# A change to a kernel

A Trainium2 kernel in Tile for eight cores. Each change is traced through the code before it is run; then its result is given, and at the end why.

## The inputs

From the reference program:

~~~python
kernel_name = 'mk_sandwich_d1_jaxref_r8_11794c'
~~~

The reference program's inputs, by name, type and shape, before any split over the cores:

~~~text
L0_attn_x: bfloat16 [8, 1024, 128]
L0_attn_Wq: bfloat16 [128, 128]
L0_attn_Wk: bfloat16 [128, 128]
L0_attn_Wv: bfloat16 [128, 128]
L0_attn_Wo: bfloat16 [128, 128]
L0_attn_bo: bfloat16 [128]
L0_attn_ln_g: bfloat16 [128]
L0_attn_ln_b: bfloat16 [128]
L0_attn_q_gamma: bfloat16 [64]
L0_attn_k_gamma: bfloat16 [64]
L0_ffn_W_up: bfloat16 [64, 1024]
L0_ffn_A_up: bfloat16 [64, 64, 32]
L0_ffn_B_up: bfloat16 [64, 64, 32]
L0_ffn_scale_up: bfloat16 [1]
L0_ffn_bias_up: bfloat16 [4096]
L0_ffn_W_down: bfloat16 [64, 4096]
L0_ffn_A_down: bfloat16 [64, 32, 64]
L0_ffn_B_down: bfloat16 [64, 32, 64]
L0_ffn_scale_down: bfloat16 [1]
L0_ffn_bias_down: bfloat16 [1024]
~~~

## The kernel

This version passes the check below.

~~~python
import math
from concourse import mybir
F = mybir.dt.float32
R = mybir.dt.float32r
H = mybir.dt.float16
B = mybir.dt.bfloat16
I32 = mybir.dt.int32
U32 = mybir.dt.uint32
AF = mybir.ActivationFunctionType
ALU = mybir.AluOpType
AX = mybir.AxisListType
ENG = mybir.EngineType
def input_shard_spec():
    return {"L0_attn_x": (("core_a", "core_b", "hbm"), None, None)}
def col(ap):
    return ap.rearrange("(p o) -> p o", o=1)
def row(ap):
    return ap.rearrange("(o p) -> o p", o=1)
def flat(ap):
    n = len(ap.shape) - 1
    names = " ".join("abcdef"[:n])
    return ap.rearrange("p %s -> p (%s)" % (names, names)) if n > 1 else ap
def kernel(tc, ins, outs):
    nc = tc.nc
    I = {k.replace("L0_attn_", "").replace("L0_ffn_", "f_"): v for k, v in ins.items()}
    with tc.sbuf_pool(name="sb", bufs=1) as sb, tc.psum_pool(name="ps", bufs=8) as psp, \
            tc.sbuf_pool(name="rot", bufs=3) as rot:
        with tc.manual_schedule(engines={ENG.PE, ENG.Activation, ENG.DVE, ENG.SP}):
            with tc.manual_schedule(engines={ENG.Pool}):
                exchange = body(tc, nc, I, outs[0], sb, psp, rot)
            exchange()
def body(tc, nc, I, out, sb, psp, rot):
    V, A, G, PE, SP = nc.vector, nc.scalar, nc.gpsimd, nc.tensor, nc.sync
    TAGS = {}
    for n, group in enumerate((("rawu", "every0"), ("rawd", "every1"), ("va", "x1h"), ("wds", "t0"), ("tabu", "abd"), ("wdn", "Bg", "vd"), ("Ag", "Bgd"), ("xs", "y"),
                               ("xT", "oT0"), ("qb", "oT1"), ("rq", "xl"), ("kT", "x1"), ("qT", "hilo"), ("wup", "xh"),
                               ("x", "XT"))):
        for g in group:
            TAGS[g] = "tag%d" % n
    def S(name, shape, dt):
        return sb.tile(shape, dt, name=name, tag=TAGS.get(name, name))
    def PS():
        return psp.tile([128, 512], F, name="pa", tag="pa")
    def ROT(name, shape, dt):
        return rot.tile(shape, dt, name=name, tag="p")
    x = S("x", [128, 8, 128], B)
    SP.dma_start(out=x[:], in_=I["x"][0].rearrange("(t r) c -> t r c", r=8))
    wqkv = S("wqkv", [128, 3, 128], B)
    for n, w in enumerate(("Wq", "Wk", "Wv")):
        A.dma_start(out=wqkv[:, n], in_=I[w][:, :])
    A.preload_act_table_set("natural_log_exp_and_others")
    lngb = S("lngb", [128, 2], B)
    SP.dma_start(out=lngb[:, 0:1], in_=col(I["ln_g"][:]))
    SP.dma_start(out=lngb[:, 1:2], in_=col(I["ln_b"][:]))
    gq = S("gq", [128, 2], B)
    for h in range(2):
        SP.dma_start(out=gq[64 * h:64 * h + 64, 0:1], in_=col(I["q_gamma"][:]))
        SP.dma_start(out=gq[64 * h:64 * h + 64, 1:2], in_=col(I["k_gamma"][:]))
    wo = S("wo", [128, 128], B)
    SP.dma_start(out=wo[:], in_=I["Wo"][:, :])
    bo = S("bo", [65, 128], B)
    SP.dma_start(out=bo[64:65, :], in_=row(I["bo"][:]))
    wup = S("wup", [64, 1024], B)
    SP.dma_start(out=wup[:], in_=I["f_W_up"][:, :])
    rawu = S("rawu", [128, 2, 2048], B)
    rawd = S("rawd", [128, 2, 2048], B)
    raw = {}
    wdn = S("wdn", [64, 4096], B)
    for n, nm in enumerate(("A_up", "B_up", "B_down", "A_down")):
        rw = rawd if n > 1 else rawu
        for h in range(2):
            SP.dma_start(out=rw[64 * h:64 * h + 64, n % 2], in_=I["f_" + nm].rearrange("e a b -> e (a b)"))
        raw[nm] = rw[:, n % 2]
        if n == 1:
            SP.dma_start(out=wdn[:], in_=I["f_W_down"][:, :])
    bup = S("bup", [128, 2, 64], B)
    for h in range(4):
        SP.dma_start(out=bup[64 * (h // 2):64 * (h // 2) + 64, h % 2], in_=I["f_bias_up"].rearrange("(o p) -> o p", o=64))
    bdn = S("bdn", [128, 2, 32], B)
    G.memset(bdn[:], 0.0)
    for h in range(2):
        SP.dma_start(out=bdn[0:32, h], in_=I["f_bias_down"].rearrange("(o p) -> o p", o=32))
    scl = S("scl", [128, 2], B)
    SP.dma_start(out=scl[:, 0:1], in_=row(I["f_scale_up"][:]).to_broadcast([128, 1]))
    SP.dma_start(out=scl[:, 1:2], in_=row(I["f_scale_down"][:]).to_broadcast([128, 1]))
    warm_in = S("warm_in", [128, 512], B)
    V.memset(warm_in[:], 0.0)
    idf = S("idf", [128, 128], F)
    G.memset(idf[:], 0.0)
    G.affine_select(out=idf[:], in_=idf[:], compare_op=ALU.not_equal, fill=1.0, base=0, pattern=[[-1, 128]], channel_multiplier=1)
    io = S("io", [128, 128], F)
    G.iota(io[:], pattern=[[1, 128]], base=0, channel_multiplier=0, allow_small_or_imprecise_dtypes=True)
    eps = S("eps", [128, 4], F)
    for n, v in enumerate((1e-10, 1e-18, math.log(8.0), 1e-5)):
        V.memset(eps[:, n:n + 1], v)
    bone = S("bone", [128, 128], R)
    V.memset(bone[:].bitcast(F), 0.0)
    for h in range(2):
        V.memset(bone[64 * h:64 * h + 64, 64 * h:64 * h + 64].bitcast(F), 1.0)
    woa = S("woa", [65, 2, 130], R)
    V.memset(woa[:].bitcast(F), 0.0)
    V.memset(woa[64:65, :, 128:129].bitcast(F), 1.0)
    bvz = S("bvz", [128, 65], F)
    V.memset(bvz[:], 0.0)
    lbd = S("lbd", [128, 2, 64], F)
    V.memset(lbd[:], 0.0)
    va = S("va", [128, 8, 2, 66], R)
    V.memset(va[:, :, :, 64:65].bitcast(F), 1.0)
    idr = S("idr", [128, 128], R)
    V.tensor_copy(idr[:], idf[:])
    idb = S("idb", [128, 128], B)
    V.tensor_copy(idb[:], idf[:])
    idh = S("idh", [128, 128], H)
    foldf = S("foldf", [128, 64], F)
    foldb = S("foldb", [128, 32], H)
    folda = S("folda", [128, 2, 16], H)
    offs = S("offs", [128, 2], F)
    def warm(n):
        w = PS()
        for _ in range(n):
            PE.matmul(w[:, 0:512], lhsT=warm_in[:, 0:128], rhs=warm_in[:], start=True, stop=True)
    warm(7)
    tabu = S("tabu", [128, 2, 64, 2, 32], B)
    G.memset(flat(tabu[:]).bitcast(F), 0.0)
    wdT = S("wdT", [128, 64, 2, 64], B)
    G.memset(flat(wdT[:]).bitcast(F), 0.0)
    xc = S("xc", [128, 8, 128], F)
    tabd = S("tabd", [128, 2, 32, 2, 64], B)
    xbd = S("xbd", [128, 64, 4, 32], H)
    tab = {"A_up": tabu[:, 0], "B_up": tabu[:, 1], "B_down": tabd[:, 0], "A_down": tabd[:, 1]}
    def tab_copy(e, nm):
        na = 64 if nm.endswith("up") else 32
        for h in range(2):
            e.tensor_copy(tab[nm][64 * h:64 * h + 64, :, h, :], raw[nm][64 * h:64 * h + 64, :].rearrange("p (a b) -> p a b", a=na))
    mu = S("mu", [128, 8], F)
    var = S("var", [128, 8], F)
    tmp8 = S("tmp8", [128, 8], F)
    st = S("st", [128, 8, 6], F)
    s = S("s", [128, 8], F)
    nms = S("nms", [128, 8], F)
    def stats(st, mu, var, tmp):
        V.tensor_tensor(tmp, st[:, :, 1], st[:, :, 4], op=ALU.subtract)
        V.tensor_tensor(var, st[:, :, 2], st[:, :, 5], op=ALU.add)
        V.scalar_tensor_tensor(tmp, tmp, 32.0, tmp, ALU.mult, ALU.mult)
        V.tensor_tensor(mu, st[:, :, 1], st[:, :, 4], op=ALU.add)
        V.tensor_tensor(var, var, tmp, op=ALU.add)
        V.tensor_scalar(mu, mu, 0.5, None, ALU.mult)
    gcol = S("gcol", [128, 1], F)
    V.tensor_copy(gcol[:], lngb[:, 0:1])
    wt = PS()
    wtb = wt[:].bitcast(B)
    for n in range(3):
        PE.transpose(wtb[:, 128 * n:128 * n + 128], wqkv[:, n], idb[:])
    wT = S("wT", [128, 3, 128], R)
    A.activation(flat(wT[:]), wtb[:, 0:384], AF.Identity, scale=gcol[:])
    wTb = S("wTb", [128, 3, 128], B)
    A.copy(flat(wTb[:]), wtb[:, 0:384])
    bqk = PS()
    for n in range(3):
        PE.matmul(bqk[:, n:n + 1], lhsT=wTb[:, n], rhs=lngb[:, 1:2], start=True, stop=True)
    warm(3)
    for r in range(8):
        V.bn_stats(st[:, r], x[:, r])
    stats(st[:], mu[:], var[:], tmp8[:])
    A.activation(s[:], var[:], AF.Ln, scale=(1.0 + 1e-5) / 128.0, bias=eps[:, 0:1])
    A.activation(s[:], s[:], AF.Exp, scale=-0.5)
    bias = S("bias", [128, 3], F)
    V.tensor_copy(bias[:], bqk[:, 0:3])
    gam = S("gam", [128, 1], F)
    V.tensor_tensor(gam[:], gq[:, 0:1], gq[:, 1:2], op=ALU.mult)
    V.scalar_tensor_tensor(nms[:], mu[:], -1.0, s[:], ALU.mult, ALU.mult)
    xs = S("xs", [128, 8, 128], R)
    for r in (0, 3, 1, 6, 2, 7, 4, 5):
        if r in (3, 6, 7):
            A.activation(xs[:, r], x[:, r], AF.Identity, scale=s[:, r:r + 1], bias=nms[:, r:r + 1])
        else:
            V.tensor_scalar(xs[:, r], x[:, r], mu[:, r:r + 1], s[:, r:r + 1], ALU.subtract, ALU.mult)
    V.tensor_copy(idh[:], idf[:])
    V.tensor_tensor(foldf[:], idf[:, 0:64], idf[:, 64:128], op=ALU.add)
    V.tensor_tensor(foldb[:], foldf[:, 0:32], foldf[:, 32:64], op=ALU.add)
    f3 = foldf[:].rearrange("p (u t g) -> p u t g", u=2, t=2)
    V.tensor_tensor(folda[:], f3[:, :, 0], f3[:, :, 1], op=ALU.add)
    V.tensor_reduce(offs[:, 0:1], foldf[:, 32:64], axis=AX.X, op=ALU.add)
    V.tensor_reduce(offs[:, 1:2], f3[:, :, 1], axis=AX.XY, op=ALU.add)
    V.tensor_scalar(offs[:], offs[:], 64.0, None, ALU.mult)
    hc = [slice(0, 512), slice(512, 1024)]
    xT = S("xT", [128, 1024], R)
    for c in range(2):
        xtp = PS()
        for r in range(4):
            PE.transpose(xtp[:, 128 * r:128 * r + 128].bitcast(R), xs[:, 4 * c + r], idr[:])
        (A.copy if c == 0 else V.tensor_copy)(xT[:, hc[c]], xtp[:])
    qsq = ROT("qsq", [128, 1024], R)
    ksq = ROT("ksq", [128, 1024], R)
    kT = S("kT", [128, 1024], R)
    qb = S("qb", [128, 1024], F)
    rq = S("rq", [128, 1024], F)
    sclf = S("sclf", [128, 2], F)
    qT = S("qT", [128, 1024], R)
    kp, qp, vp = [], [], []
    for c in range(2):
        for lst, w in ((kp, 1), (qp, 0)):
            t = PS()
            PE.matmul(t[:], lhsT=wT[:, w], rhs=xT[:, hc[c]], start=True, stop=True)
            lst.append(t)
    for c in range(2):
        t = PS()
        for r in range(4):
            q = 4 * c + r
            PE.matmul(t[:, 128 * r:128 * r + 128], lhsT=xT[:, 128 * q:128 * q + 128], rhs=wT[:, 2], start=True, stop=True)
        vp.append(t)
    A.activation(ksq[:, hc[0]], kp[0][:], AF.Square, bias=bias[:, 1:2])
    V.tensor_scalar(qb[:, hc[0]], qp[0][:], bias[:, 0:1], None, ALU.add)
    A.activation(qsq[:, hc[0]], qb[:, hc[0]], AF.Square)
    V.tensor_scalar(kT[:, hc[0]], kp[0][:], bias[:, 1:2], gam[:], ALU.add, ALU.mult)
    A.activation(ksq[:, hc[1]], kp[1][:], AF.Square, bias=bias[:, 1:2])
    V.tensor_scalar(kT[:, hc[1]], kp[1][:], bias[:, 1:2], gam[:], ALU.add, ALU.mult)
    nk, nq = PS(), PS()
    bcol = bone[:].rearrange("p (h d) -> p h d", h=2)[:, :, 0]
    for r in range(4):
        PE.matmul(nk[:, 2 * r:2 * r + 2], lhsT=ksq[:, 128 * r:128 * r + 128], rhs=bcol, start=True, stop=True)
    PE.matmul(nq[:], lhsT=bone[:], rhs=qsq[:, hc[0]], start=True, stop=True)
    for r in range(4, 8):
        PE.matmul(nk[:, 2 * r:2 * r + 2], lhsT=ksq[:, 128 * r:128 * r + 128], rhs=bcol, start=True, stop=True)
    warm(3)
    rk = S("rk", [128, 16], F)
    A.activation(rq[:, hc[0]], nq[:], AF.Ln, bias=eps[:, 1:2])
    V.tensor_scalar(rk[:], nk[:, 0:16], 64e-16, None, ALU.max)
    A.activation(rq[:, hc[0]], rq[:, hc[0]], AF.Exp, scale=-0.5)
    A.activation(rk[:], rk[:], AF.Ln)
    V.scalar_tensor_tensor(qT[:, hc[0]], rq[:, hc[0]], 1.25e7, qb[:, hc[0]], ALU.min, ALU.mult)
    A.activation(rk[:], rk[:], AF.Exp, scale=-0.5, bias=eps[:, 2:3])
    V.tensor_scalar(qb[:, hc[1]], qp[1][:], bias[:, 0:1], None, ALU.add)
    for c in range(2):
        V.tensor_copy(va[:, 4 * c:4 * c + 4, :, 0:64], vp[c][:].rearrange("p (r h d) -> p r h d", r=4, h=2))
    V.tensor_copy(sclf[:], scl[:])
    tab_copy(G, "A_up")
    G.tensor_tensor(qsq[:, hc[1]], qb[:, hc[1]], qb[:, hc[1]], op=ALU.mult)
    tab_copy(G, "B_up")
    for r in range(8):
        G.tensor_scalar(xc[:, r], x[:, r], mu[:, r:r + 1], None, ALU.subtract)
    G.memset(flat(xbd[:]).bitcast(F), 0.0)
    G.memset(flat(tabd[:]).bitcast(F), 0.0)
    for nm in ("A_down", "B_down"):
        tab_copy(G, nm)
    wupT = S("wupT", [128, 8, 64], B)
    woc = S("woc", [64, 2, 128], F)
    wos = S("wos", [64, 2], F)
    woT = S("woT", [128, 128], F)
    bof = S("bof", [65, 129], F)
    wds = S("wds", [128, 32, 64], B)
    hold = {}
    def f_q1():
        nq1 = PS()
        PE.matmul(nq1[:], lhsT=bone[:], rhs=qsq[:, hc[1]], start=True, stop=True)
        A.activation(rq[:, hc[1]], nq1[:], AF.Ln, bias=eps[:, 1:2])
        A.activation(rq[:, hc[1]], rq[:, hc[1]], AF.Exp, scale=-0.5)
        V.scalar_tensor_tensor(qT[:, hc[1]], rq[:, hc[1]], 1.25e7, qb[:, hc[1]], ALU.min, ALU.mult)
    def f_wo_pe():
        w = hold["w"] = PS()
        wb = w[:].bitcast(B)
        for h in range(2):
            PE.transpose(wb[0:64, 128 * h:128 * h + 128], wo[:, 64 * h:64 * h + 64], idb[:])
        PE.transpose(wb[:, 256:384], wo[:], idb[:])
        for r in range(8):
            PE.transpose(wb[:, 384 + 64 * r:448 + 64 * r], wup[:, 128 * r:128 * r + 128], idb[0:64, 0:64])
    def f_wo_dve():
        wb = hold["w"][:].bitcast(B)
        V.tensor_copy(flat(woc[:]), wb[0:64, 0:256])
        V.tensor_copy(woT[:], wb[:, 256:384])
        V.tensor_reduce(wos[:], woc[:], axis=AX.X, op=ALU.add)
        V.tensor_copy(flat(wupT[:]), wb[:, 384:896])
        V.tensor_scalar(wos[:], wos[:], 1.0 / 128, None, ALU.mult)
        V.tensor_copy(bvz[:, 64:65], bias[:, 2:3])
        for h in range(2):
            V.tensor_scalar(woa[0:64, h, 0:128], woc[:, h], wos[:, h:h + 1], None, ALU.subtract)
    def f_bo():
        w = PS()
        PE.matmul(w[0:65, 0:128], lhsT=bvz[:], rhs=woT[:], start=True, stop=True)
        V.tensor_tensor(bof[64:65, 0:128], w[64:65, 0:128], bo[64:65, :], op=ALU.add)
        V.tensor_reduce(bof[64:65, 128:129], bof[64:65, 0:128], axis=AX.X, op=ALU.add)
        V.tensor_scalar(bof[64:65, 128:129], bof[64:65, 128:129], 1.0 / 128, None, ALU.mult)
        V.tensor_scalar(woa[64:65, 0, 0:128], bof[64:65, 0:128], bof[64:65, 128:129], None, ALU.subtract)
    def f_wd_pe(c):
        w = PS()
        wb = w[:].bitcast(B)
        for o in range(16):
            PE.transpose(wb[:, 64 * o:64 * o + 64], wdn[:, 128 * (16 * c + o):128 * (16 * c + o) + 128], idb[0:64, 0:64])
        V.tensor_copy(flat(wds[:, 16 * c:16 * c + 16]), wb[:, 0:1024])
    def f_wd_place():
        wd4 = wdT[:].rearrange("p (c two) h e -> p c two h e", two=2)
        for h in range(2):
            for o2 in range(2):
                V.tensor_copy(wd4[64 * h:64 * h + 64, :, o2, h, :], wds[64 * o2:64 * o2 + 64])
    oT = [S("oT%d" % g, [65, 2, 512], R) for g in range(2)]
    den = S("den", [128, 8, 2], F)
    at = S("at", [128, 8, 128], F)
    t0 = S("t0", [128, 8, 128], F)
    ssa = S("ssa", [128, 8], F)
    ss1 = S("ss1", [128, 8], F)
    rsa = S("rsa", [128, 8], F)
    rs1 = S("rs1", [128, 8], F)
    junk = S("junk", [128, 8, 128], H)
    x1c = S("x1c", [128, 8, 128], F)
    x1 = S("x1", [128, 8, 128], F)
    xh = S("xh", [128, 1024], H)
    xl = S("xl", [128, 1024], H)
    XT = S("XT", [128, 32, 32], H)
    hilo = S("hilo", [128, 2, 1024], H)
    acc = {}
    def c_evac(g, e0, e1):
        for h, e in enumerate((e0, e1)):
            (A.copy if e is A else V.tensor_copy)(oT[g][:, h], acc[g, h][0:65, :])
    def c_proj(q):
        yp = PS()
        y3 = yp[:, 0:260].rearrange("p (h c) -> p h c", h=2)
        for h in range(2):
            PE.matmul(y3[:, h, :], lhsT=oT[q // 4][:, h, 128 * (q % 4):128 * (q % 4) + 128], rhs=woa[:, h, :], start=True, stop=True)
        return y3
    def square(e, q, src, acc_out):
        if e is A:
            A.activation(junk[:, q], src[:, q], AF.Square, accum_out=acc_out[:, q:q + 1])
        else:
            V.scalar_tensor_tensor(junk[:, q], src[:, q], 1.0, src[:, q], ALU.mult, ALU.mult, accum_out=acc_out[:, q:q + 1])
    def c_rec(q, y3):
        V.reciprocal(den[:, q, :], y3[:, :, 128])
    def c_t0(e, q, y3):
        if e is A:
            A.activation(t0[:, q], y3[:, 0, 0:128], AF.Identity, scale=den[:, q, 0:1])
        else:
            V.tensor_scalar(t0[:, q], y3[:, 0, 0:128], den[:, q, 0:1], None, ALU.mult)
    def c_at(q, y3):
        V.scalar_tensor_tensor(at[:, q], y3[:, 1, 0:128], den[:, q, 1:2], t0[:, q], ALU.mult, ALU.add)
    def c_rs(g, dst, src):
        gs = slice(4 * g, 4 * g + 4)
        A.activation(dst[:, gs], src[:, gs], AF.Ln, scale=1.0 / 128, bias=eps[:, 3:4])
        A.activation(dst[:, gs], dst[:, gs], AF.Exp, scale=-0.5)
    def c_x1c(q):
        V.scalar_tensor_tensor(x1c[:, q], at[:, q], rsa[:, q:q + 1], xc[:, q], ALU.mult, ALU.add)
    def c_hi(e, q):
        if e is A:
            A.activation(xh[:, 128 * q:128 * q + 128], x1c[:, q], AF.Identity, scale=rs1[:, q:q + 1])
        else:
            e.tensor_scalar(xh[:, 128 * q:128 * q + 128], x1c[:, q], rs1[:, q:q + 1], None, ALU.mult)
    def c_lo(e, q):
        e.scalar_tensor_tensor(xl[:, 128 * q:128 * q + 128], x1c[:, q], rs1[:, q:q + 1], xh[:, 128 * q:128 * q + 128], ALU.mult, ALU.subtract)
    def c_xt(g):
        gs = slice(512 * g, 512 * g + 512)
        V.transpose(XT[:].rearrange("p g i -> p i g")[:, 16 * g:16 * g + 16, :], xh[:, gs].rearrange("p (i j) -> p i j", i=16))
    def c_xbd(g):
        for tb in range(4):
            for t2 in range(2):
                for k2 in range(2):
                    q = 2 * t2 + k2
                    G.tensor_copy(xbd[32 * q:32 * q + 32, 16 * tb:16 * tb + 16, q, 16 * g:16 * g + 16], XT[32 * tb:32 * tb + 32, 16 * t2:16 * t2 + 16, 16 * g:16 * g + 16])
    def c_tr(g):
        gs = slice(512 * g, 512 * g + 512)
        for w, src in enumerate((xh, xl)):
            tph = PS()[:].bitcast(H)
            for r in range(4):
                q = 4 * g + r
                PE.transpose(tph[:, 128 * r:128 * r + 128], src[:, 128 * q:128 * q + 128], idh[:])
            V.tensor_copy(hilo[:, w, gs], tph[:, 0:512])
    def c_logits(g, lg):
        for w in range(2):
            for r in range(4):
                q = 4 * g + r
                PE.matmul(lg[:, 0:64], lhsT=hilo[:, w, 128 * q:128 * q + 128], rhs=wupT[:, q], start=(g == 0 and w == 0 and r == 0), stop=(g == 1 and w == 1 and r == 3))
    def f_proj0(r2):
        hold["y"] = [c_proj(2 * r2), c_proj(2 * r2 + 1)]
    def f_comb0(r2):
        qs = list(zip((2 * r2, 2 * r2 + 1), hold["y"]))
        for q, y3 in qs:
            c_rec(q, y3)
        for q, y3 in qs:
            c_t0(V, q, y3)
        for q, y3 in qs:
            c_at(q, y3)
        for q, y3 in qs:
            square(V, q, at, ssa)
    def f_x1c():
        c_rs(0, rsa, ssa)
        for q in range(4):
            c_x1c(q)
        for q in range(4):
            square(V, q, x1c, ss1)
    fill = {(0, 0): [f_q1], (0, 1): [f_wo_pe, f_wo_dve], (0, 3): [f_bo], (0, 4): [lambda: f_wd_pe(0)], (0, 5): [lambda: f_wd_pe(1)],
            (0, 6): [f_wd_place],
            (1, 0): [lambda: c_evac(0, V, V)], (1, 2): [lambda: f_proj0(0), lambda: f_comb0(0)], (1, 4): [lambda: f_proj0(1), lambda: f_comb0(1)],
            (1, 6): [f_x1c]}
    def av(g, kt, p):
        for h in range(2):
            PE.matmul(acc[g, h][0:65, :], lhsT=va[:, kt, h, 0:65], rhs=p[:, h], start=(kt == 0), stop=(kt == 7))
    prev = None
    for g in range(2):
        for kt in range(8):
            sps = [PS(), PS()]
            for h in range(2):
                hs = slice(64 * h, 64 * h + 64)
                PE.matmul(sps[h][:], lhsT=kT[hs, 128 * kt:128 * kt + 128], rhs=qT[hs, hc[g]], start=True, stop=True)
            p = ROT("p", [128, 2, 512], R)
            for h in range(2):
                A.activation(p[:, h], sps[h][:], AF.Exp, scale=rk[:, 2 * kt + h:2 * kt + h + 1])
            if prev is not None:
                if prev[1] == 0:
                    for h in range(2):
                        acc[prev[0], h] = PS()
                av(*prev)
            prev = (g, kt, p)
            for f in fill.get((g, kt), ()):
                f()
    av(*prev)
    c_evac(1, V, A)
    c_rs(0, rs1, ss1)
    ys = {q: c_proj(q) for q in range(4, 8)}
    warm(3)
    for q in range(4):
        c_hi(G, q)
    for q in range(4, 8):
        c_rec(q, ys[q])
    for q in range(4, 8):
        c_t0(A, q, ys[q])
        c_at(q, ys[q])
        if q < 7:
            square(A, q, at, ssa)
    square(V, 7, at, ssa)
    c_rs(1, rsa, ssa)
    for q in range(4):
        c_lo(V, q)
    c_tr(0)
    warm(3)
    for q in range(4, 8):
        c_x1c(q)
        if q < 7:
            square(A, q, x1c, ss1)
    square(V, 7, x1c, ss1)
    lg = PS()
    c_logits(0, lg)
    warm(4)
    c_rs(1, rs1, ss1)
    c_xt(0)
    c_hi(V, 4)
    for q in (5, 6, 7):
        c_hi(A, q)
    for q in range(4, 8):
        c_lo(V, q)
    c_tr(1)
    A.preload_act_table_set("gelu_and_others")
    c_logits(1, lg)
    warm(4)
    c_xbd(0)
    def top2(lgp, nm, sc, ps):
        mx = S("mx" + nm, [128, 8], F)
        ix = S("ix" + nm, [128, 8], U32)
        ixf = S("ixf" + nm, [128, 2], F)
        d = S("d" + nm, [128, 1], F)
        pr = S("pr" + nm, [128, 2], F)
        V.max(mx[ps], lgp)
        V.tensor_tensor(d[ps], mx[ps, 0:1], mx[ps, 1:2], op=ALU.subtract)
        A.activation(d[ps], d[ps], AF.Tanh, scale=0.5)
        V.max_index(ix[ps], mx[ps], lgp)
        V.tensor_copy(ixf[ps], ix[ps, 0:2])
        def probs():
            V.tensor_scalar(pr[ps, 0:1], d[ps], 0.5, 0.5, ALU.mult, ALU.add)
            V.tensor_scalar(pr[ps, 1:2], d[ps], -0.5, 0.5, ALU.mult, ALU.add)
            V.tensor_scalar(pr[ps], pr[ps], sc[ps], None, ALU.mult)
            return pr
        return ixf, probs
    al = slice(0, 128)
    ixu, probs = top2(lg[:, 0:64], "u", sclf[:, 0:1], al)
    ohu = S("ohu", [128, 2, 64], H)
    ohs = S("ohs", [128, 2, 64], H)
    for k in range(2):
        V.tensor_scalar(ohu[:, k], io[:, 0:64], ixu[:, k:k + 1], None, ALU.is_equal)
    oT2 = S("oT2", [128, 2, 128], H)
    def up_oh(n, src):
        otp = PS()
        otph = otp[:].bitcast(H)
        PE.transpose(otph[:, 0:128], flat(src[:]), idh[:])
        if n == 0:
            A.copy(oT2[:, n], otph[:, 0:128])
        else:
            V.tensor_copy(oT2[:, n], otph[:, 0:128])
    up_oh(0, ohu)
    c_xt(1)
    c_xbd(1)
    pru = probs()
    for k in range(2):
        V.tensor_scalar(ohs[:, k], ohu[:, k], pru[:, k:k + 1], None, ALU.mult)
    cnt = [0]
    def evac(d_, s_, e=None):
        cnt[0] += 1
        if e is A or (e is None and cnt[0] % 2):
            A.copy(d_, s_)
        else:
            V.tensor_copy(d_, s_)
    Ag = S("Ag", [128, 64, 64], H)
    Bg = S("Bg", [128, 64, 64], H)
    def gather_up(nm, n, dst, c):
        gp = PS()
        g3 = gp[:].rearrange("p (a g) -> p a g", g=64)
        oh = oT2[:, n].rearrange("p (h t g) -> p h t g", h=4, t=2)
        for a in range(8):
            for t2 in range(2):
                PE.matmul(g3[64 * t2:64 * t2 + 64, a, :], lhsT=flat(tab[nm][:, 8 * c + a]), rhs=oh[:, :, t2, :], start=True, stop=True)
        evac(dst[:, 8 * c:8 * c + 8, :], g3)
    gather_up("A_up", 0, Ag, 0)
    up_oh(1, ohs)
    for c in range(1, 8):
        gather_up("A_up", 0, Ag, c)
    for c in range(8):
        gather_up("B_up", 1, Bg, c)
    for r in range(8):
        G.tensor_scalar(x1[:, r], x1c[:, r], mu[:, r:r + 1], None, ALU.add)
    x1h = S("x1h", [128, 2, 4, 128], F)
    for hf in range(2):
        for rh in range(2):
            SP.dma_start(out=x1h[64 * rh:64 * rh + 64, hf], in_=x1[64 * hf:64 * hf + 64, 4 * rh:4 * rh + 4])
    ht = S("ht", [128, 2, 32, 64], H)
    wsb = S("wsb", [128, 64, 64], H)
    def up_w(hf, c2, u, e):
        wpp = PS()
        w3 = wpp[:].rearrange("p (g q) -> p g q", q=64)
        g0 = 32 * hf + 16 * u + 8 * c2
        for g in range(8):
            PE.matmul(w3[:, g, :], lhsT=flat(xbd[:, g0 + g]), rhs=Bg[:, :, g0 + g], start=True, stop=True)
        evac(flat(wsb[:, g0:g0 + 8, :]), wpp[:], e)
    def up_y(hf, c2):
        y3 = []
        for t2 in range(2):
            rs = slice(64 * t2, 64 * t2 + 64)
            y3.append(PS()[:].rearrange("p (g o) -> p g o", o=64))
            PE.matmul(y3[t2], lhsT=flat(bup[rs]), rhs=idb[rs, 64 * t2:64 * t2 + 64].unsqueeze(1).to_broadcast([64, 8, 64]), start=True, stop=False, skip_group_check=True)
        for g in range(8):
            for u in range(2):
                gi = 32 * hf + 16 * u + 8 * c2 + g
                for t2 in range(2):
                    rs = slice(64 * t2, 64 * t2 + 64)
                    PE.matmul(y3[t2][64 * u:64 * u + 64, g, :], lhsT=wsb[rs, gi, :], rhs=Ag[rs, :, gi], start=False, stop=True, skip_group_check=True)
        for t2 in range(2):
            g0 = 16 * hf + 8 * c2
            A.activation(ht[:, t2, g0:g0 + 8, :], y3[t2], AF.Gelu)
    ixo = S("ixo", [128, 4], F)
    ohd = S("ohd", [128, 4, 128], H)
    oTd = S("oTd", [128, 2, 2, 64], H)
    def dn_logits(hf):
        lgp = PS()
        for o in range(64):
            PE.matmul(lgp[:, 0:32], lhsT=flat(wdT[:, o]), rhs=ht[:, :, 16 * hf:16 * hf + 16, o], start=(o == 0), stop=(o == 63))
        return lgp
    def dn_fold(hf, lgp):
        for t2 in range(2):
            V.tensor_copy(lbd[64 * t2:64 * t2 + 64, hf, 32 * t2:32 * t2 + 32], lgp[64 * t2:64 * t2 + 64, 0:32])
        lg2 = PS()
        ps = slice(64 * hf, 64 * hf + 64)
        PE.matmul(lg2[ps, 0:64], lhsT=lbd[:, hf], rhs=foldf[:], start=True, stop=True)
        return lg2
    def dn_top(hf, lg2):
        ps = slice(64 * hf, 64 * hf + 64)
        ixd, probs = top2(lg2[ps, 0:64], "d%d" % hf, sclf[:, 1:2], ps)
        for w in (1, 0):
            V.tensor_scalar(ixo[ps, 2 * w:2 * w + 2], ixd[ps], offs[ps, w:w + 1], None, ALU.add)
        for k in range(2):
            V.tensor_scalar(ohd[ps, 2 + k], io[ps], ixo[ps, 2 + k:3 + k], None, ALU.is_equal)
        prd = probs()
        for k in range(2):
            V.tensor_scalar(ohd[ps, k], io[ps], ixo[ps, k:k + 1], prd[ps, k:k + 1], ALU.is_equal, ALU.mult)
    def dn_oh(hf):
        ps = slice(64 * hf, 64 * hf + 64)
        op = PS()
        for w in (2, 3, 0, 1):
            rhs = foldb[ps, :] if w < 2 else folda[ps].rearrange("p t g -> p (t g)")
            PE.matmul(op[:, 32 * w:32 * w + 32], lhsT=ohd[ps, w], rhs=rhs, start=True, stop=True)
        V.tensor_copy(oTd[:, hf].rearrange("p a b -> p (a b)"), op[:, 0:128])
    Bgd = S("Bgd", [128, 2, 32, 2, 32], H)
    abd = S("abd", [128, 2, 2, 32, 2, 32], H)
    vd = S("vd", [128, 2, 16, 2, 2, 32], H)
    bdw = flat(bdn[:])
    def gather_dn(nm, w, hf, c, e):
        gp = PS()
        g4 = gp[:].rearrange("p (a f) -> p a f", f=64)
        for a in range(8):
            PE.matmul(g4[:, a], lhsT=flat(tab[nm][:, 8 * c + a]), rhs=oTd[:, hf, w], start=True, stop=True)
        if w == 0:
            evac(Bgd[:, hf, 8 * c:8 * c + 8].rearrange("p a k g -> p (a k g)"), gp[:], e)
        else:
            for t2 in range(2):
                evac(abd[64 * t2:64 * t2 + 64, hf, t2, 8 * c:8 * c + 8].rearrange("p a k g -> p (a k g)"), gp[64 * t2:64 * t2 + 64, :], e)
    def dn_v(hf, c, es):
        v3 = [PS()[:].rearrange("p (g f) -> p g f", f=64) for _ in range(2)]
        for g in range(8):
            g16 = 8 * c + g
            for t2 in range(2):
                for u in range(2):
                    rs = slice(64 * u, 64 * u + 64)
                    PE.matmul(v3[u][64 * t2:64 * t2 + 64, g, :], lhsT=ht[rs, t2, 16 * hf + g16, :], rhs=Bgd[rs, hf, :, :, 16 * t2 + g16].rearrange("p a k -> p k a"), start=True, stop=True)
        for u in range(2):
            evac(vd[:, hf, 8 * c:8 * c + 8, u].rearrange("p g k q -> p g (k q)"), v3[u], es[u])
    bdw = flat(bdn[:])
    yd = {}
    def dn_y(hf):
        yd[hf] = PS()
        y4 = yd[hf][:].rearrange("p (t g o) -> p t g o", t=2, o=16)
        for rh in range(2):
            ps = slice(64 * rh, 64 * rh + 64)
            PE.matmul(y4[ps], lhsT=bdw, rhs=idb[:, 16 * rh:16 * rh + 16].unsqueeze(1).unsqueeze(1).to_broadcast([128, 2, 16, 16]), start=True, stop=False, skip_group_check=True)
        for g in range(16):
            for k in range(2):
                for u in range(2):
                    for rh in range(2):
                        q = 2 * rh + u
                        PE.matmul(y4[32 * q:32 * q + 32, :, g, :], lhsT=vd[:, hf, g, u, k, :], rhs=abd[:, hf, :, 16 * rh:16 * rh + 16, k, 16 * u + g], start=False, stop=(k == 1), skip_group_check=True)
    y = S("y", [128, 2, 4, 128], F)
    st2 = S("st2", [128, 2, 4, 6], F)
    mu2 = S("mu2", [128, 2, 4], F)
    var2 = S("var2", [128, 2, 4], F)
    tmp2 = S("tmp2", [128, 2, 4], F)
    rs2 = S("rs2", [128, 2, 4], F)
    nm2 = S("nm2", [128, 2, 4], F)
    fin = [S("fin%d" % h, [128, 4, 128], B) for h in range(2)]
    def last(hf):
        yT = flat(y[:, hf]).rearrange("p (o q) -> p o q", o=16)
        V.transpose(yT, yd[hf][:].rearrange("p (t o) -> p o t", o=16))
        for r in range(4):
            V.bn_stats(st2[:, hf, r], y[:, hf, r])
        stats(st2[:, hf], mu2[:, hf], var2[:, hf], tmp2[:, hf])
        A.activation(rs2[:, hf], var2[:, hf], AF.Ln, scale=1.0 / 128, bias=eps[:, 3:4])
        A.activation(rs2[:, hf], rs2[:, hf], AF.Exp, scale=-0.5)
        V.scalar_tensor_tensor(nm2[:, hf], mu2[:, hf], -1.0, rs2[:, hf], ALU.mult, ALU.mult)
        for r in range(4):
            if r % 2 == 0:
                V.tensor_scalar(y[:, hf, r], y[:, hf, r], mu2[:, hf, r:r + 1], rs2[:, hf, r:r + 1], ALU.subtract, ALU.mult)
            else:
                A.activation(y[:, hf, r], y[:, hf, r], AF.Identity, scale=rs2[:, hf, r:r + 1], bias=nm2[:, hf, r:r + 1])
        V.tensor_tensor(flat(fin[hf][:]), flat(y[:, hf]), flat(x1h[:, hf]), op=ALU.add)
    G.memset(flat(abd[:]).bitcast(F), 0.0)
    up_w(0, 0, 0, A)
    up_w(0, 0, 1, V)
    up_w(0, 1, 0, A)
    up_w(0, 1, 1, V)
    up_y(0, 0)
    up_w(1, 0, 0, V)
    up_w(1, 0, 1, V)
    up_y(0, 1)
    up_w(1, 1, 0, V)
    up_w(1, 1, 1, V)
    up_y(1, 0)
    l0 = dn_logits(0)
    l20 = dn_fold(0, l0)
    dn_top(0, l20)
    up_y(1, 1)
    l1 = dn_logits(1)
    dn_oh(0)
    gather_dn("A_down", 1, 0, 0, A)
    l21 = dn_fold(1, l1)
    dn_top(1, l21)
    A.preload_act_table_set("natural_log_exp_and_others")
    for c in range(1, 4):
        gather_dn("A_down", 1, 0, c, (A, V, A, A)[c])
    for c in range(4):
        gather_dn("B_down", 0, 0, c, (V, A, V, A)[c])
    dn_oh(1)
    dn_v(0, 0, (A, V))
    dn_v(0, 1, (A, A))
    for c in range(4):
        gather_dn("A_down", 1, 1, c, (V, A, V, A)[c])
    for c in range(4):
        gather_dn("B_down", 0, 1, c, (V, A, V, A)[c])
    dn_y(0)
    dn_v(1, 0, (A, V))
    dn_v(1, 1, (A, V))
    last(0)
    dn_y(1)
    last(1)
    every = [S("every%d" % h, [128, 8, 512], B) for h in range(2)]
    def exchange():
        with tc.collective(replica_groups=[list(range(8))], shared_outs=[e[:] for e in every], sems=2) as cc:
            for hf in range(2):
                cc.remote_dma_broadcast_einops(every[hf][:], flat(fin[hf][:]), remote_sem=cc.sems[hf], repeat="R p f -> S p R f")
            for hf in range(2):
                cc.wait_inc(cc.sems[hf], 16, acquire=[every[hf][:]])
        ov = out.rearrange("b (h t e r) c -> h e t b (r c)", h=2, t=64, e=2)
        for hf in range(2):
            for rh in range(2):
                SP.dma_start(out=ov[hf, rh], in_=every[hf][64 * rh:64 * rh + 64])
    return exchange
~~~

## The check

Each version is built for the chip and then run in the instruction-level simulator with its race detector on. The run must end, and the outputs must be finite and agree with the reference within bounds. A version can fail by a data race, a semaphore race, a deadlock, NaN or inf, wrong values, a read of memory that it has not written, or a refusal by the build. The simulator fills memory that was never written with NaN and refuses most reads of bytes that still belong to an earlier tile. Tile gives a tile its slot at its first write; tiles of one tag take their slots in the order in which the code first writes them, while other ready work may be reordered; a deadlock over slots is found when the kernel is built.

## Change 1, to the kernel above

~~~diff
--- before.py
+++ after.py
@@ -1,5 +1,6 @@
 import math
 from concourse import mybir
+from concourse.replica_groups import get_cc_xor_peer_info
 F = mybir.dt.float32
 R = mybir.dt.float32r
 H = mybir.dt.float16
@@ -32,7 +33,7 @@
 def body(tc, nc, I, out, sb, psp, rot):
     V, A, G, PE, SP = nc.vector, nc.scalar, nc.gpsimd, nc.tensor, nc.sync
     TAGS = {}
-    for n, group in enumerate((("rawu", "every0"), ("rawd", "every1"), ("va", "x1h"), ("wds", "t0"), ("tabu", "abd"), ("wdn", "Bg", "vd"), ("Ag", "Bgd"), ("xs", "y"),
+    for n, group in enumerate((("rawu", "every0"), ("rawd", "every1"), ("wds", "t0", "every2"), ("va", "x1h"), ("tabu", "abd"), ("wdn", "Bg", "vd"), ("Ag", "Bgd"), ("xs", "y"),
                                ("xT", "oT0"), ("qb", "oT1"), ("rq", "xl"), ("kT", "x1"), ("qT", "hilo"), ("wup", "xh"),
                                ("x", "XT"))):
         for g in group:
@@ -83,6 +84,7 @@
     scl = S("scl", [128, 2], B)
     SP.dma_start(out=scl[:, 0:1], in_=row(I["f_scale_up"][:]).to_broadcast([128, 1]))
     SP.dma_start(out=scl[:, 1:2], in_=row(I["f_scale_down"][:]).to_broadcast([128, 1]))
+    pid = nc.sync.partition_id()
     warm_in = S("warm_in", [128, 512], B)
     V.memset(warm_in[:], 0.0)
     idf = S("idf", [128, 128], F)
@@ -90,6 +92,8 @@
     G.affine_select(out=idf[:], in_=idf[:], compare_op=ALU.not_equal, fill=1.0, base=0, pattern=[[-1, 128]], channel_multiplier=1)
     io = S("io", [128, 128], F)
     G.iota(io[:], pattern=[[1, 128]], base=0, channel_multiplier=0, allow_small_or_imprecise_dtypes=True)
+    ioh = S("ioh", [128, 128], H)
+    G.tensor_copy(ioh[:], io[:])
     eps = S("eps", [128, 4], F)
     for n, v in enumerate((1e-10, 1e-18, math.log(8.0), 1e-5)):
         V.memset(eps[:, n:n + 1], v)
@@ -155,10 +159,10 @@
     A.activation(flat(wT[:]), wtb[:, 0:384], AF.Identity, scale=gcol[:])
     wTb = S("wTb", [128, 3, 128], B)
     A.copy(flat(wTb[:]), wtb[:, 0:384])
+    warm(6)
     bqk = PS()
     for n in range(3):
         PE.matmul(bqk[:, n:n + 1], lhsT=wTb[:, n], rhs=lngb[:, 1:2], start=True, stop=True)
-    warm(3)
     for r in range(8):
         V.bn_stats(st[:, r], x[:, r])
     stats(st[:], mu[:], var[:], tmp8[:])
@@ -195,7 +199,7 @@
     kT = S("kT", [128, 1024], R)
     qb = S("qb", [128, 1024], F)
     rq = S("rq", [128, 1024], F)
-    sclf = S("sclf", [128, 2], F)
+    sgn = S("sgn", [128, 2, 2], F)
     qT = S("qT", [128, 1024], R)
     kp, qp, vp = [], [], []
     for c in range(2):
@@ -203,26 +207,29 @@
             t = PS()
             PE.matmul(t[:], lhsT=wT[:, w], rhs=xT[:, hc[c]], start=True, stop=True)
             lst.append(t)
-    for c in range(2):
+    nk, nq = PS(), PS()
+    bcol = bone[:].rearrange("p (h d) -> p h d", h=2)[:, :, 0]
+    def vmm(c):
         t = PS()
         for r in range(4):
             q = 4 * c + r
             PE.matmul(t[:, 128 * r:128 * r + 128], lhsT=xT[:, 128 * q:128 * q + 128], rhs=wT[:, 2], start=True, stop=True)
         vp.append(t)
+    def nkmm(r0):
+        for r in range(r0, r0 + 4):
+            PE.matmul(nk[:, 2 * r:2 * r + 2], lhsT=ksq[:, 128 * r:128 * r + 128], rhs=bcol, start=True, stop=True)
     A.activation(ksq[:, hc[0]], kp[0][:], AF.Square, bias=bias[:, 1:2])
     V.tensor_scalar(qb[:, hc[0]], qp[0][:], bias[:, 0:1], None, ALU.add)
     A.activation(qsq[:, hc[0]], qb[:, hc[0]], AF.Square)
     V.tensor_scalar(kT[:, hc[0]], kp[0][:], bias[:, 1:2], gam[:], ALU.add, ALU.mult)
     A.activation(ksq[:, hc[1]], kp[1][:], AF.Square, bias=bias[:, 1:2])
     V.tensor_scalar(kT[:, hc[1]], kp[1][:], bias[:, 1:2], gam[:], ALU.add, ALU.mult)
-    nk, nq = PS(), PS()
-    bcol = bone[:].rearrange("p (h d) -> p h d", h=2)[:, :, 0]
-    for r in range(4):
-        PE.matmul(nk[:, 2 * r:2 * r + 2], lhsT=ksq[:, 128 * r:128 * r + 128], rhs=bcol, start=True, stop=True)
+    vmm(0)
+    nkmm(0)
     PE.matmul(nq[:], lhsT=bone[:], rhs=qsq[:, hc[0]], start=True, stop=True)
-    for r in range(4, 8):
-        PE.matmul(nk[:, 2 * r:2 * r + 2], lhsT=ksq[:, 128 * r:128 * r + 128], rhs=bcol, start=True, stop=True)
-    warm(3)
+    vmm(1)
+    nkmm(4)
+    warm(5)
     rk = S("rk", [128, 16], F)
     A.activation(rq[:, hc[0]], nq[:], AF.Ln, bias=eps[:, 1:2])
     V.tensor_scalar(rk[:], nk[:, 0:16], 64e-16, None, ALU.max)
@@ -233,7 +240,8 @@
     V.tensor_scalar(qb[:, hc[1]], qp[1][:], bias[:, 0:1], None, ALU.add)
     for c in range(2):
         V.tensor_copy(va[:, 4 * c:4 * c + 4, :, 0:64], vp[c][:].rearrange("p (r h d) -> p r h d", r=4, h=2))
-    V.tensor_copy(sclf[:], scl[:])
+    V.tensor_scalar(sgn[:, :, 0], scl[:], 0.5, None, ALU.mult)
+    V.tensor_scalar(sgn[:, :, 1], scl[:], -0.5, None, ALU.mult)
     tab_copy(G, "A_up")
     G.tensor_tensor(qsq[:, hc[1]], qb[:, hc[1]], qb[:, hc[1]], op=ALU.mult)
     tab_copy(G, "B_up")
@@ -300,7 +308,7 @@
     ss1 = S("ss1", [128, 8], F)
     rsa = S("rsa", [128, 8], F)
     rs1 = S("rs1", [128, 8], F)
-    junk = S("junk", [128, 8, 128], H)
+    junk = S("junk", [128, 8, 128], F)
     x1c = S("x1c", [128, 8, 128], F)
     x1 = S("x1", [128, 8, 128], F)
     xh = S("xh", [128, 1024], H)
@@ -354,13 +362,14 @@
                     q = 2 * t2 + k2
                     G.tensor_copy(xbd[32 * q:32 * q + 32, 16 * tb:16 * tb + 16, q, 16 * g:16 * g + 16], XT[32 * tb:32 * tb + 32, 16 * t2:16 * t2 + 16, 16 * g:16 * g + 16])
     def c_tr(g):
-        gs = slice(512 * g, 512 * g + 512)
-        for w, src in enumerate((xh, xl)):
-            tph = PS()[:].bitcast(H)
+        res = []
+        for src in (xh, xl):
+            tph = PS()[:].bitcast(H)[:, 0:512]
             for r in range(4):
                 q = 4 * g + r
                 PE.transpose(tph[:, 128 * r:128 * r + 128], src[:, 128 * q:128 * q + 128], idh[:])
-            V.tensor_copy(hilo[:, w, gs], tph[:, 0:512])
+            res.append(tph)
+        return res
     def c_logits(g, lg):
         for w in range(2):
             for r in range(4):
@@ -379,15 +388,14 @@
         for q, y3 in qs:
             square(V, q, at, ssa)
     def f_x1c():
-        c_rs(0, rsa, ssa)
         for q in range(4):
             c_x1c(q)
         for q in range(4):
             square(V, q, x1c, ss1)
-    fill = {(0, 0): [f_q1], (0, 1): [f_wo_pe, f_wo_dve], (0, 3): [f_bo], (0, 4): [lambda: f_wd_pe(0)], (0, 5): [lambda: f_wd_pe(1)],
+    fill = {(0, 0): [f_wo_pe, f_wo_dve], (0, 2): [f_q1], (0, 3): [f_bo], (0, 4): [lambda: f_wd_pe(0)], (0, 5): [lambda: f_wd_pe(1)],
             (0, 6): [f_wd_place],
-            (1, 0): [lambda: c_evac(0, V, V)], (1, 2): [lambda: f_proj0(0), lambda: f_comb0(0)], (1, 4): [lambda: f_proj0(1), lambda: f_comb0(1)],
-            (1, 6): [f_x1c]}
+            (1, 0): [lambda: c_evac(0, V, V)], (1, 1): [lambda: f_proj0(0), lambda: f_comb0(0)], (1, 3): [lambda: f_proj0(1), lambda: f_comb0(1)],
+            (1, 5): [lambda: c_rs(0, rsa, ssa), f_x1c], (1, 7): [lambda: c_rs(0, rs1, ss1)]}
     def av(g, kt, p):
         for h in range(2):
             PE.matmul(acc[g, h][0:65, :], lhsT=va[:, kt, h, 0:65], rhs=p[:, h], start=(kt == 0), stop=(kt == 7))
@@ -411,67 +419,72 @@
                 f()
     av(*prev)
     c_evac(1, V, A)
-    c_rs(0, rs1, ss1)
-    ys = {q: c_proj(q) for q in range(4, 8)}
-    warm(3)
     for q in range(4):
         c_hi(G, q)
-    for q in range(4, 8):
+    ys = {q: c_proj(q) for q in range(4, 8)}
+    for q in (4, 5):
         c_rec(q, ys[q])
     for q in range(4, 8):
         c_t0(A, q, ys[q])
+    c_at(4, ys[4])
+    for q in (6, 7):
+        c_rec(q, ys[q])
+    for q in (5, 6, 7):
         c_at(q, ys[q])
-        if q < 7:
-            square(A, q, at, ssa)
+    for q in (4, 5, 6):
+        square(A, q, at, ssa)
     square(V, 7, at, ssa)
-    c_rs(1, rsa, ssa)
     for q in range(4):
         c_lo(V, q)
-    c_tr(0)
-    warm(3)
+    warm(4)
+    tr0 = c_tr(0)
+    c_rs(1, rsa, ssa)
+    c_xt(0)
     for q in range(4, 8):
         c_x1c(q)
-        if q < 7:
-            square(A, q, x1c, ss1)
+    A.copy(hilo[:, 0, 0:512], tr0[0])
+    for q in (4, 5, 6):
+        square(A, q, x1c, ss1)
     square(V, 7, x1c, ss1)
+    V.tensor_copy(hilo[:, 1, 0:512], tr0[1])
+    warm(5)
     lg = PS()
     c_logits(0, lg)
-    warm(4)
     c_rs(1, rs1, ss1)
-    c_xt(0)
     c_hi(V, 4)
     for q in (5, 6, 7):
         c_hi(A, q)
     for q in range(4, 8):
         c_lo(V, q)
-    c_tr(1)
+    warm(2)
+    tr1 = c_tr(1)
+    A.copy(hilo[:, 0, 512:1024], tr1[0])
+    V.tensor_copy(hilo[:, 1, 512:1024], tr1[1])
     A.preload_act_table_set("gelu_and_others")
     c_logits(1, lg)
     warm(4)
     c_xbd(0)
-    def top2(lgp, nm, sc, ps):
+    def top2(lgp, nm, n, ps):
         mx = S("mx" + nm, [128, 8], F)
         ix = S("ix" + nm, [128, 8], U32)
-        ixf = S("ixf" + nm, [128, 2], F)
         d = S("d" + nm, [128, 1], F)
         pr = S("pr" + nm, [128, 2], F)
         V.max(mx[ps], lgp)
         V.tensor_tensor(d[ps], mx[ps, 0:1], mx[ps, 1:2], op=ALU.subtract)
         A.activation(d[ps], d[ps], AF.Tanh, scale=0.5)
         V.max_index(ix[ps], mx[ps], lgp)
-        V.tensor_copy(ixf[ps], ix[ps, 0:2])
         def probs():
-            V.tensor_scalar(pr[ps, 0:1], d[ps], 0.5, 0.5, ALU.mult, ALU.add)
-            V.tensor_scalar(pr[ps, 1:2], d[ps], -0.5, 0.5, ALU.mult, ALU.add)
-            V.tensor_scalar(pr[ps], pr[ps], sc[ps], None, ALU.mult)
+            V.scalar_tensor_tensor(pr[ps], sgn[ps, n], d[ps], sgn[ps, n, 0:1].to_broadcast([ps.stop - ps.start, 2]), ALU.mult, ALU.add)
             return pr
-        return ixf, probs
+        return ix, probs
     al = slice(0, 128)
-    ixu, probs = top2(lg[:, 0:64], "u", sclf[:, 0:1], al)
+    ixu, probs = top2(lg[:, 0:64], "u", 0, al)
     ohu = S("ohu", [128, 2, 64], H)
     ohs = S("ohs", [128, 2, 64], H)
+    ixf = S("ixf", [128, 2], F)
+    V.tensor_copy(ixf[:], ixu[:, 0:2])
     for k in range(2):
-        V.tensor_scalar(ohu[:, k], io[:, 0:64], ixu[:, k:k + 1], None, ALU.is_equal)
+        V.tensor_scalar(ohu[:, k], ioh[:, 0:64], ixf[:, k:k + 1], None, ALU.is_equal)
     oT2 = S("oT2", [128, 2, 128], H)
     def up_oh(n, src):
         otp = PS()
@@ -543,28 +556,26 @@
     ixo = S("ixo", [128, 4], F)
     ohd = S("ohd", [128, 4, 128], H)
     oTd = S("oTd", [128, 2, 2, 64], H)
-    def dn_logits(hf):
-        lgp = PS()
-        for o in range(64):
-            PE.matmul(lgp[:, 0:32], lhsT=flat(wdT[:, o]), rhs=ht[:, :, 16 * hf:16 * hf + 16, o], start=(o == 0), stop=(o == 63))
-        return lgp
-    def dn_fold(hf, lgp):
+    lgd = {}
+    def dn_logits(hf, o0, o1):
+        if o0 == 0:
+            lgd[hf] = PS()
+        for o in range(o0, o1):
+            PE.matmul(lgd[hf][:, 0:32], lhsT=flat(wdT[:, o]), rhs=ht[:, :, 16 * hf:16 * hf + 16, o], start=(o == 0), stop=(o == 63))
+    def dn_top(hf):
         for t2 in range(2):
-            V.tensor_copy(lbd[64 * t2:64 * t2 + 64, hf, 32 * t2:32 * t2 + 32], lgp[64 * t2:64 * t2 + 64, 0:32])
+            V.tensor_copy(lbd[64 * t2:64 * t2 + 64, hf, 32 * t2:32 * t2 + 32], lgd[hf][64 * t2:64 * t2 + 64, 0:32])
         lg2 = PS()
         ps = slice(64 * hf, 64 * hf + 64)
         PE.matmul(lg2[ps, 0:64], lhsT=lbd[:, hf], rhs=foldf[:], start=True, stop=True)
-        return lg2
-    def dn_top(hf, lg2):
-        ps = slice(64 * hf, 64 * hf + 64)
-        ixd, probs = top2(lg2[ps, 0:64], "d%d" % hf, sclf[:, 1:2], ps)
-        for w in (1, 0):
-            V.tensor_scalar(ixo[ps, 2 * w:2 * w + 2], ixd[ps], offs[ps, w:w + 1], None, ALU.add)
+        ixd, probs = top2(lg2[ps, 0:64], "d%d" % hf, 1, ps)
+        for w in (0, 1):
+            V.tensor_scalar(ixo[ps, 2 * w:2 * w + 2], ixd[ps, 0:2], offs[ps, w:w + 1], None, ALU.add)
         for k in range(2):
-            V.tensor_scalar(ohd[ps, 2 + k], io[ps], ixo[ps, 2 + k:3 + k], None, ALU.is_equal)
+            V.tensor_scalar(ohd[ps, 2 + k], ioh[ps], ixo[ps, 2 + k:3 + k], None, ALU.is_equal)
         prd = probs()
         for k in range(2):
-            V.tensor_scalar(ohd[ps, k], io[ps], ixo[ps, k:k + 1], prd[ps, k:k + 1], ALU.is_equal, ALU.mult)
+            V.tensor_scalar(ohd[ps, k], ioh[ps], ixo[ps, k:k + 1], prd[ps, k:k + 1], ALU.is_equal, ALU.mult)
     def dn_oh(hf):
         ps = slice(64 * hf, 64 * hf + 64)
         op = PS()
@@ -617,22 +628,23 @@
     tmp2 = S("tmp2", [128, 2, 4], F)
     rs2 = S("rs2", [128, 2, 4], F)
     nm2 = S("nm2", [128, 2, 4], F)
-    fin = [S("fin%d" % h, [128, 4, 128], B) for h in range(2)]
-    def last(hf):
-        yT = flat(y[:, hf]).rearrange("p (o q) -> p o q", o=16)
-        V.transpose(yT, yd[hf][:].rearrange("p (t o) -> p o t", o=16))
+    fin = [S("fin0", [128, 4, 128], B), S("fin1", [128, 2, 128], B), S("fin2", [128, 2, 128], B)]
+    yT = {}
+    def norm(hf):
+        V.transpose(flat(y[:, hf]).rearrange("p (o q) -> p o q", o=16), yd[hf][:].rearrange("p (t o) -> p o t", o=16))
         for r in range(4):
             V.bn_stats(st2[:, hf, r], y[:, hf, r])
         stats(st2[:, hf], mu2[:, hf], var2[:, hf], tmp2[:, hf])
         A.activation(rs2[:, hf], var2[:, hf], AF.Ln, scale=1.0 / 128, bias=eps[:, 3:4])
         A.activation(rs2[:, hf], rs2[:, hf], AF.Exp, scale=-0.5)
         V.scalar_tensor_tensor(nm2[:, hf], mu2[:, hf], -1.0, rs2[:, hf], ALU.mult, ALU.mult)
-        for r in range(4):
-            if r % 2 == 0:
-                V.tensor_scalar(y[:, hf, r], y[:, hf, r], mu2[:, hf, r:r + 1], rs2[:, hf, r:r + 1], ALU.subtract, ALU.mult)
-            else:
-                A.activation(y[:, hf, r], y[:, hf, r], AF.Identity, scale=rs2[:, hf, r:r + 1], bias=nm2[:, hf, r:r + 1])
-        V.tensor_tensor(flat(fin[hf][:]), flat(y[:, hf]), flat(x1h[:, hf]), op=ALU.add)
+    def apply(e, hf, r):
+        if e is A:
+            A.activation(y[:, hf, r], y[:, hf, r], AF.Identity, scale=rs2[:, hf, r:r + 1], bias=nm2[:, hf, r:r + 1])
+        else:
+            e.tensor_scalar(y[:, hf, r], y[:, hf, r], mu2[:, hf, r:r + 1], rs2[:, hf, r:r + 1], ALU.subtract, ALU.mult)
+    def resid(e, hf, r0, r1, dst):
+        e.tensor_tensor(flat(dst), flat(y[:, hf, r0:r1]), flat(x1h[:, hf, r0:r1]), op=ALU.add)
     G.memset(flat(abd[:]).bitcast(F), 0.0)
     up_w(0, 0, 0, A)
     up_w(0, 0, 1, V)
@@ -645,42 +657,64 @@
     up_w(1, 1, 0, V)
     up_w(1, 1, 1, V)
     up_y(1, 0)
-    l0 = dn_logits(0)
-    l20 = dn_fold(0, l0)
-    dn_top(0, l20)
+    dn_logits(0, 0, 64)
+    dn_top(0)
     up_y(1, 1)
-    l1 = dn_logits(1)
+    dn_logits(1, 0, 24)
     dn_oh(0)
-    gather_dn("A_down", 1, 0, 0, A)
-    l21 = dn_fold(1, l1)
-    dn_top(1, l21)
+    dn_logits(1, 24, 64)
+    for c in range(4):
+        gather_dn("B_down", 0, 0, c, (A, V, A, A)[c])
+    dn_top(1)
     A.preload_act_table_set("natural_log_exp_and_others")
-    for c in range(1, 4):
-        gather_dn("A_down", 1, 0, c, (A, V, A, A)[c])
+    dn_v(0, 0, (A, A))
+    dn_v(0, 1, (A, V))
     for c in range(4):
-        gather_dn("B_down", 0, 0, c, (V, A, V, A)[c])
-    dn_oh(1)
-    dn_v(0, 0, (A, V))
-    dn_v(0, 1, (A, A))
+        gather_dn("A_down", 1, 0, c, (A, V, A, V)[c])
+        if c == 1:
+            dn_oh(1)
     for c in range(4):
-        gather_dn("A_down", 1, 1, c, (V, A, V, A)[c])
-    for c in range(4):
-        gather_dn("B_down", 0, 1, c, (V, A, V, A)[c])
+        gather_dn("B_down", 0, 1, c, (A, V, A, V)[c])
     dn_y(0)
     dn_v(1, 0, (A, V))
     dn_v(1, 1, (A, V))
-    last(0)
+    for c in range(4):
+        gather_dn("A_down", 1, 1, c, (A, V, A, V)[c])
+    norm(0)
+    for r in range(4):
+        apply(A, 0, r)
+    resid(G, 0, 0, 4, fin[0][:])
     dn_y(1)
-    last(1)
-    every = [S("every%d" % h, [128, 8, 512], B) for h in range(2)]
+    norm(1)
+    apply(V, 1, 0)
+    apply(A, 1, 1)
+    apply(V, 1, 2)
+    resid(V, 1, 0, 2, fin[1][:])
+    apply(A, 1, 3)
+    resid(V, 1, 2, 4, fin[2][:])
+    every = [S("every0", [128, 8, 512], B), S("every1", [128, 8, 256], B), S("every2", [128, 8, 256], B)]
     def exchange():
-        with tc.collective(replica_groups=[list(range(8))], shared_outs=[e[:] for e in every], sems=2) as cc:
-            for hf in range(2):
-                cc.remote_dma_broadcast_einops(every[hf][:], flat(fin[hf][:]), remote_sem=cc.sems[hf], repeat="R p f -> S p R f")
-            for hf in range(2):
-                cc.wait_inc(cc.sems[hf], 16, acquire=[every[hf][:]])
+        with tc.collective(replica_groups=[list(range(8))], shared_outs=[e[:] for e in every], sems=3) as cc:
+            for arm in tc.SwitchCoreId([ENG.Pool], n=128):
+                rank = arm.logical % 8
+                if rank == 0:
+                    cc.wait_entry_barrier(synchronizes=[e[:] for e in every])
+                    n = sum(bin(get_cc_xor_peer_info(arm.logical ^ r, r).peer_dma_mask).count("1") for r in range(1, 8))
+                    for h in range(3):
+                        cc.wait_inc(cc.sems[h], n, acquire=[every[h][:]])
+                else:
+                    p = get_cc_xor_peer_info(arm.logical, rank)
+                    for h in range(3):
+                        cc.remote_dma(every[h][:, rank], flat(fin[h][:]), remote_sem=cc.sems[h], pid=p.peer_pid,
+                                      routing_id=p.peer_routing_id, dma_engine_mask=p.peer_dma_mask)
         ov = out.rearrange("b (h t e r) c -> h e t b (r c)", h=2, t=64, e=2)
-        for hf in range(2):
+        for h, (hf, c0, c1) in enumerate(((0, 0, 512), (1, 0, 256), (1, 256, 512))):
             for rh in range(2):
-                SP.dma_start(out=ov[hf, rh], in_=every[hf][64 * rh:64 * rh + 64])
+                ps = slice(64 * rh, 64 * rh + 64)
+                SP.dma_start(out=ov[hf, rh][:, 0, c0:c1], in_=flat(fin[h][ps]))
+        with tc.If(pid == 0):
+            for h, (hf, c0, c1) in enumerate(((0, 0, 512), (1, 0, 256), (1, 256, 512))):
+                for rh in range(2):
+                    ps = slice(64 * rh, 64 * rh + 64)
+                    SP.dma_start(out=ov[hf, rh][:, 1:8, c0:c1], in_=every[h][ps, 1:8])
     return exchange
~~~

### Trace

1. The hunks in order, without judgement.
 - Import of `get_cc_xor_peer_info`.
 - `TAGS`: `every2` joins `wds` and `t0`.
 - `pid` register on SP, and a new fp16 tile `ioh`.
 - The `warm` calls move.
 - `sclf` becomes `sgn` [128,2,2].
 - V matmuls and `nk` matmuls become `vmm`/`nkmm`, interleaved.
 - `junk` becomes fp32, 2048 to 4096 bytes per partition.
 - `c_tr` returns PSUM views, and the copies to `hilo` move out.
 - `fill` is rescheduled.
 - The block after the attention loop is reordered: `den`, `t0`, `at`, `ssa`, `rsa`, `x1c`, `ss1`, `rs1`, `hilo`.
 - `top2` returns u32 indices; `probs` is one instruction.
 - `dn_logits`/`dn_top` are split differently, and the tail gathers are reordered.
 - `last` is split into `norm`, `apply`, `resid`; `fin` and `every` become three tiles each.
 - The exchange becomes sends to rank 0 with three semaphores, then an SP `If`.

2. Tags. `wds` is 32*64*2 = 4096 bytes, `t0` is 8*128*4 = 4096, `every2` is 8*256*2 = 4096. Does `t0` wait for readers of `wds`? `f_wd_place` at (0,6) is the last reader; `t0` is first written by `f_comb0(0)` at (1,1). That sharing closes.

3. `ioh`. `G.iota(io[:]...)` writes 0..127, then `G.tensor_copy(ioh[:], io[:])` converts. Integers to 127 are exact in fp16, and the copy is SBUF to SBUF on GpSimd. Compares use `ixf` or `ixo` (fp32) as scalars. `ixo` comes from `ixd[ps, 0:2]` as u32 plus `offs`; the Trainium skill's VectorE page states that integer operands are converted to fp32 internally, exact below 2^24. Closed.

4. PSUM slots around the QKV block, 8 in all. First-write order: kp0, qp0, kp1, qp1, vp0, nk, nq, vp1 make eight. The next `warm(5)` tile is the ninth. Could it wait on something behind it on PE? kp0 is freed by the Square into `ksq` and the `kT` write, neither of which needs a later PE instruction. No cycle is seen.

5. `fill`. At (0,0) `f_wo_dve` reads `bias` and `hold["w"]`, both written. At (0,2) `f_q1` writes the second half of `qT`, read only from g=1. `f_comb0` at (1,1) and (1,3) gives `ssa` for q 0..3; `c_rs(0, rsa, ssa)` at (1,5) follows; `f_x1c` gives `ss1`; `c_rs(0, rs1, ss1)` at (1,7) follows. `oT[0]` is written at (1,0), before `f_proj0(0)`. Every producer here precedes its reader.

6. The reordered block after the loop. The new text is:
 `for q in (4, 5): c_rec(q, ys[q])`
 `for q in range(4, 8): c_t0(A, q, ys[q])`
 `c_at(4, ys[4])`
 `for q in (6, 7): c_rec(q, ys[q])`
 `c_rec` does `V.reciprocal(den[:, q, :], y3[:, :, 128])`. `c_t0` on ScalarE does `A.activation(t0[:, q], y3[:, 0, 0:128], AF.Identity, scale=den[:, q, 0:1])`.
 Question: has `den[:, 6, :]` been written when `c_t0(A, 6, ...)` is issued?
 - Writers of `den` so far: `f_comb0(0)` writes q 0 and 1, `f_comb0(1)` writes q 2 and 3, the new loop writes 4 and 5.
 - Trip q=4 reads columns written by `c_rec(4)`: good. Trip q=5: good.
 - Trip q=6 reads `den[:, 6, 0:1]`, with no earlier writer. Trip q=7 reads `den[:, 7, 0:1]`, likewise.

7. Can the later `c_rec(6)` serve that read? Dependencies come from the access history in the order the code issues instructions. The read of `den[:, 6]` is recorded first, so the reciprocal becomes a write after a read: VectorE must wait for the ScalarE read instead of feeding it. Manual scheduling of both engines keeps ScalarE's queue in code order, and the Trainium skill says ScalarE and VectorE queues are strict FIFO. No schedule that respects the dependencies puts the reciprocal first.

8. Could an initial value be present? `den = S("den", [128, 8, 2], F)` has no memset, and its name is in no `TAGS` group, so it is the only tile of its tag. The unwritten columns therefore hold the simulator's fill, NaN. The old code ran `c_rec` for all of 4..7 before the first `c_t0`, so this exposure is new. If the read went through, the value, as an activation scale, would make `t0[:, 6]` and `t0[:, 7]` NaN, then `at`, `ssa` and everything after. The read is certain on every core.

9. Rest of that block. `c_at(5..7)` follows all the `c_rec` and `c_t0` calls. `square` gives `ssa` for 4..7 before `c_rs(1, rsa, ssa)`. `tr0` is written before `A.copy(hilo[:, 0, 0:512], tr0[0])` and `V.tensor_copy(hilo[:, 1, 0:512], tr0[1])`, and both copies precede `c_logits(0, lg)`. `tr1` likewise precedes `c_logits(1, lg)`. Nothing else is read early.

10. `probs`. With s the scale, `sgn` holds s/2 and -s/2; the instruction gives (s/2)d + s/2 and -(s/2)d + s/2, which equals s(0.5 ± 0.5d). The values match the old three instructions, and `sgn` is written before use.

11. Tail. `dn_logits(1, 0, 24)` opens one accumulation, `dn_oh(0)` writes a different PSUM tile, and `dn_logits(1, 24, 64)` finishes with `start` only at o=0. Two live tiles never share a bank, so the group is not cleared. `resid(G, 0, 0, 4, fin[0][:])` has SBUF operands only, legal on GpSimd.

12. Exchange. For rank r of the group, `arm.logical ^ rank` is the base core, so all seven send to rank 0 into `every[h][:, rank]`. Widths are 512, 256 and 256, matching `fin`. The wait is the sum of the senders' mask bits, on one semaphore per h. Other cores write only their own piece of the output; which core's output is compared is not in the printed lines. These points come after step 6 in execution.

13. Weighing. The read in step 6 is certain and is met mid-kernel, before the exchange and any question about outputs. Its first event is ScalarE reading never-written bytes of `den`. The forecast is a read of unwritten memory, with NaN as the neighbouring description of the same fault.

Verdict before the run: it reads memory that it has not written, or goes out of bounds (chance of passing: 3 in 100).

### Result

The version read memory that it had not written, or went out of bounds.

~~~text
concourse.bass_interp.WorkerFailure: Worker process crashed during simulation: 1 (exit code 1), 2 (exit code 1), 3 (exit code 1), 4 (exit code 1), 5 (exit code 1), 6 (exit code 1), 7 (exit code 1), 8 (exit code 1)
Worker 1 raised RuntimeError: Attempt to read data for sbuf tensor den_371 (id: 70) accessed memory that's uninitialized
(The other workers' errors are in this exception's `raised`, and on stderr.)
~~~

## Trying a fix

Steps 6 to 8 found this fault: tensor den_371 is `den`, and the uninitialized bytes are its columns for q = 6 and 7. Each reciprocal must precede its own `c_t0`. Splitting the `c_t0` loop supplies that and leaves the VectorE order of the change intact.

~~~diff
--- before.py
+++ after.py
@@ -425,9 +425,11 @@
     for q in (4, 5):
         c_rec(q, ys[q])
-    for q in range(4, 8):
+    for q in (4, 5):
         c_t0(A, q, ys[q])
     c_at(4, ys[4])
     for q in (6, 7):
         c_rec(q, ys[q])
+    for q in (6, 7):
+        c_t0(A, q, ys[q])
     for q in (5, 6, 7):
         c_at(q, ys[q])
~~~

Every `c_t0` now follows the `c_rec` of its own q, so ScalarE waits for VectorE on defined data. No tile is added, the order within each queue stays as it was, and the `c_rec` calls that ScalarE now waits for need no later ScalarE work, so no slot cycle arises. The risk is what the crash hid: the three semaphore totals in the exchange, the entry barrier called explicitly on rank 0 only, and outputs that are complete only on core 0. The rest of the reordered code reads in order, so a pass is more likely than not. Chance of passing: 76 in 100.

The patched version passed the check.

The run confirms that with each reciprocal ahead of its own `c_t0` the uninitialized read is gone, and that nothing it hid fails the check; the patched version was not run on a chip. The patch cures the fault. It gives up no part of the change: both queues keep their order, and ScalarE only waits for values that it needs. Calling `c_rec` for 4 to 7 before the first `c_t0` would also mend it.

## Why change 1 failed

The deciding rule is that, for most reads, a tile's bytes must be written before an instruction, in code order, reads them; a write recorded later cannot feed that read. The first half comes from the check, the second from the way Tile records dependencies in code order. In the kernel before the change, a full `c_rec` loop over 4 to 7 protected the same `c_t0` calls.

A chip would be harmed: two row blocks of `t0` would be scaled by whatever SBUF held, per the code (not run).

The trace in hindsight. The forecast was right. Steps 6 to 8 decided it, and they hold. Step 4 ends on "No cycle is seen" after examining kp0 alone, so it rests partly on a guess; step 12 left open which core's output is compared. The first result already settles step 4: a deadlock over slots is found when the kernel is built, and that version was built and crashed in the simulation. It stopped before the exchange, so it says nothing about how the exchange of step 12 runs. The patched version keeps the exchange unchanged and passed, so the exchange and the outputs raised no fault in the check; which core's output is compared is still not in the printed lines.

To carry over. When a loop that produces per-index columns is split to interleave engines, list for each index the producer's call and the first consumer's call in code order, especially where the consumer loop still spans the full range.
